# Token gather phase: staging of the gather row indices moved to VectorE, double-buffered by bin pair, with the GpSimd loop reshaped to two pairs a trip

A Trainium2 kernel in raw Bass, reviewed for correctness before it was run.

## The reference

~~~python
import numpy as np
import jax
import jax.numpy as jnp
def _softmax(x, axis=-1):
    return jax.nn.softmax(x, axis=axis)
def _gelu(x):
    return jax.nn.gelu(x, approximate=True)
def _silu(x):
    return jax.nn.silu(x)
def _sigmoid(x):
    return jax.nn.sigmoid(x)
def _layernorm(x, axis=-1, eps=1e-05):
    m = jnp.mean(x, axis=axis, keepdims=True)
    v = jnp.var(x, axis=axis, keepdims=True)
    return (x - m) / jnp.sqrt(v + eps)
def _scatter_add(tgt, idx, src, axis=0):
    return tgt.at[idx].add(src)
def _segment_sum(src, seg, n):
    return jax.ops.segment_sum(src, seg, n)
kernel_name = 'mk_vit_tower_postln_d1_tok_img768_r4_a96de0'
def setup_inputs(seed: int=0):
    np.random.seed(seed)
    _w = jnp.asarray
    def _rec_inputs():
        import jax
        import jax.numpy as jnp
        _rk = jax.random.key(seed)
        x = 7.57192e-06 + 1.00007 * jax.random.normal(jax.random.fold_in(_rk, 1), (64, 3, 518, 518), jnp.float32)
        return x
    x = _rec_inputs()
    def _L0_tok_setup():
        import jax, jax.numpy as jnp
        import numpy as np
        IMAGE_SIZE = 224
        NUM_CHANNELS = 3
        NUM_BINS = 16
        EMBED_DIM = 192
        FILTER_SIZE = 96
        CROP = 2 * FILTER_SIZE
        BIN_SIZE = CROP * CROP // NUM_BINS
        IN_FEATURES = NUM_CHANNELS * BIN_SIZE
        SEQ_LEN = NUM_BINS + 1
        def _sorted_radial_indices(H, W):
            y, x = np.meshgrid(np.arange(H), np.arange(W), indexing='ij')
            d = np.sqrt((x - W / 2.0) ** 2 + (y - H / 2.0) ** 2).reshape(-1)
            return jnp.asarray(np.argsort(d, kind='stable'))
        def _sinusoidal_pe(seq_len, d):
            pos = np.arange(seq_len)[:, None].astype(np.float32)
            div = np.exp(np.arange(0, d, 2).astype(np.float32) * (-np.log(10000.0) / d))
            pe = np.zeros((seq_len, d), dtype=np.float32)
            pe[:, 0::2] = np.sin(pos * div)
            pe[:, 1::2] = np.cos(pos * div)
            return jnp.asarray(pe)
        key = jax.random.key(seed)
        k1, k2, k3 = jax.random.split(key, 3)
        images = jax.random.normal(k1, (64, NUM_CHANNELS, IMAGE_SIZE, IMAGE_SIZE), dtype=jnp.float32)
        cls_token = jax.random.normal(k2, (1, 1, EMBED_DIM), dtype=jnp.float32)
        W = jax.random.normal(k3, (EMBED_DIM, IN_FEATURES), dtype=jnp.float32) * 0.02
        b = jnp.zeros((EMBED_DIM,), dtype=jnp.float32)
        return {'images': images, 'cls_token': cls_token, 'W': W, 'b': b}
    _L0_tok_all = _L0_tok_setup()
    _L0_tok_in = {k: v for k, v in _L0_tok_all.items() if k in ('cls_token', 'W', 'b')}
    del _L0_tok_all
    def _L0_attn_setup():
        import jax, jax.numpy as jnp
        import numpy as np
        NUM_HEADS = 12
        def _split_heads(x, N, S):
            return x.reshape(N, S, NUM_HEADS, -1).transpose(0, 2, 1, 3)
        key = jax.random.key(seed)
        ks = jax.random.split(key, 12)
        N, S, E, R, RM = (8, 256, 192, 96, 64)
        hd = E // NUM_HEADS
        s = 0.02
        return {'hidden_states': jax.random.normal(ks[0], (N, S, E), dtype=jnp.float32), 'U_Q': jax.random.normal(ks[1], (R, E), dtype=jnp.float32) * s, 'V_Q': jax.random.normal(ks[2], (E, R), dtype=jnp.float32) * s, 'U_K': jax.random.normal(ks[3], (R, E), dtype=jnp.float32) * s, 'V_K': jax.random.normal(ks[4], (E, R), dtype=jnp.float32) * s, 'U_V': jax.random.normal(ks[5], (R, E), dtype=jnp.float32) * s, 'V_V': jax.random.normal(ks[6], (E, R), dtype=jnp.float32) * s, 'bias_q': jax.random.normal(ks[7], (E,), dtype=jnp.float32) * s, 'bias_k': jax.random.normal(ks[8], (E,), dtype=jnp.float32) * s, 'bias_v': jax.random.normal(ks[9], (E,), dtype=jnp.float32) * s, 'M_U': jax.random.normal(ks[10], (hd, RM), dtype=jnp.float32) * 0.1, 'M_V': jax.random.normal(ks[11], (RM, hd), dtype=jnp.float32) * 0.1}
    _L0_attn_all = _L0_attn_setup()
    _L0_attn_in = {k: v for k, v in _L0_attn_all.items() if k in ('U_Q', 'V_Q', 'U_K', 'V_K', 'U_V', 'V_V', 'bias_q', 'bias_k', 'bias_v', 'M_U', 'M_V')}
    del _L0_attn_all
    def _L0_ffn_setup():
        import jax, jax.numpy as jnp
        import numpy as np
        N_EXPERTS = 8
        TOPK = 2
        B, S, H, F = (8, 512, 192, 768)
        key = jax.random.key(seed)
        ks = jax.random.split(key, 4)
        return {'hidden_states': jax.random.normal(ks[0], (B, S, H), dtype=jnp.float32), 'Wr': jax.random.normal(ks[1], (H, N_EXPERTS), dtype=jnp.float32) * 0.02, 'br': jnp.zeros((N_EXPERTS,), dtype=jnp.float32), 'Wfc': jax.random.normal(ks[2], (N_EXPERTS, H, F), dtype=jnp.float32) * 0.02, 'bfc': jnp.zeros((N_EXPERTS, F), dtype=jnp.float32), 'Wproj': jax.random.normal(ks[3], (N_EXPERTS, F, H), dtype=jnp.float32) * 0.02, 'bproj': jnp.zeros((N_EXPERTS, H), dtype=jnp.float32)}
    _L0_ffn_all = _L0_ffn_setup()
    _L0_ffn_in = {k: v for k, v in _L0_ffn_all.items() if k in ('Wr', 'br', 'Wfc', 'bfc', 'Wproj', 'bproj')}
    del _L0_ffn_all
    return {'x': x, 'L0_tok_cls_token': _L0_tok_in['cls_token'], 'L0_tok_W': _L0_tok_in['W'], 'L0_tok_b': _L0_tok_in['b'], 'L0_attn_U_Q': _L0_attn_in['U_Q'], 'L0_attn_V_Q': _L0_attn_in['V_Q'], 'L0_attn_U_K': _L0_attn_in['U_K'], 'L0_attn_V_K': _L0_attn_in['V_K'], 'L0_attn_U_V': _L0_attn_in['U_V'], 'L0_attn_V_V': _L0_attn_in['V_V'], 'L0_attn_bias_q': _L0_attn_in['bias_q'], 'L0_attn_bias_k': _L0_attn_in['bias_k'], 'L0_attn_bias_v': _L0_attn_in['bias_v'], 'L0_attn_M_U': _L0_attn_in['M_U'], 'L0_attn_M_V': _L0_attn_in['M_V'], 'L0_ffn_Wr': _L0_ffn_in['Wr'], 'L0_ffn_br': _L0_ffn_in['br'], 'L0_ffn_Wfc': _L0_ffn_in['Wfc'], 'L0_ffn_bfc': _L0_ffn_in['bfc'], 'L0_ffn_Wproj': _L0_ffn_in['Wproj'], 'L0_ffn_bproj': _L0_ffn_in['bproj']}
def reference(x, L0_tok_cls_token, L0_tok_W, L0_tok_b, L0_attn_U_Q, L0_attn_V_Q, L0_attn_U_K, L0_attn_V_K, L0_attn_U_V, L0_attn_V_V, L0_attn_bias_q, L0_attn_bias_k, L0_attn_bias_v, L0_attn_M_U, L0_attn_M_V, L0_ffn_Wr, L0_ffn_br, L0_ffn_Wfc, L0_ffn_bfc, L0_ffn_Wproj, L0_ffn_bproj):
    import jax
    import jax.numpy as jnp
    def _L0_tok_ref(images, cls_token, W, b):
        import jax, jax.numpy as jnp
        import numpy as np
        IMAGE_SIZE = 224
        NUM_CHANNELS = 3
        NUM_BINS = 16
        EMBED_DIM = 192
        FILTER_SIZE = 96
        CROP = 2 * FILTER_SIZE
        BIN_SIZE = CROP * CROP // NUM_BINS
        IN_FEATURES = NUM_CHANNELS * BIN_SIZE
        SEQ_LEN = NUM_BINS + 1
        def _sorted_radial_indices(H, W):
            y, x = np.meshgrid(np.arange(H), np.arange(W), indexing='ij')
            d = np.sqrt((x - W / 2.0) ** 2 + (y - H / 2.0) ** 2).reshape(-1)
            return jnp.asarray(np.argsort(d, kind='stable'))
        def _sinusoidal_pe(seq_len, d):
            pos = np.arange(seq_len)[:, None].astype(np.float32)
            div = np.exp(np.arange(0, d, 2).astype(np.float32) * (-np.log(10000.0) / d))
            pe = np.zeros((seq_len, d), dtype=np.float32)
            pe[:, 0::2] = np.sin(pos * div)
            pe[:, 1::2] = np.cos(pos * div)
            return jnp.asarray(pe)
        B, C, H, Wd = images.shape
        f = jnp.fft.fftshift(jnp.fft.fft2(images))
        y, x = jnp.meshgrid(jnp.arange(H), jnp.arange(Wd), indexing='ij')
        mask = (jnp.abs(x - Wd // 2) <= FILTER_SIZE) & (jnp.abs(y - H // 2) <= FILTER_SIZE)
        f = f * mask.astype(f.dtype)
        cy, cx = (H // 2, Wd // 2)
        f = f[:, :, cy - FILTER_SIZE:cy + FILTER_SIZE, cx - FILTER_SIZE:cx + FILTER_SIZE]
        power = jnp.abs(f).astype(jnp.float32)
        idx = _sorted_radial_indices(CROP, CROP)
        power_sorted = power.reshape(B, C, CROP * CROP)[:, :, idx]
        ps = power_sorted.reshape(B, C, NUM_BINS, BIN_SIZE)
        tokens = ps.transpose(0, 2, 1, 3).reshape(B, NUM_BINS, C * BIN_SIZE)
        tokens = jnp.einsum('bnf,ef->bne', tokens, W) + b
        cls = jnp.broadcast_to(cls_token, (B, 1, EMBED_DIM))
        tokens = jnp.concatenate([cls, tokens], axis=1)
        tokens = tokens + _sinusoidal_pe(SEQ_LEN, EMBED_DIM)[None]
        return tokens
    def _L0_attn_ref(hidden_states, U_Q, V_Q, U_K, V_K, U_V, V_V, bias_q, bias_k, bias_v, M_U, M_V):
        import jax, jax.numpy as jnp
        import numpy as np
        NUM_HEADS = 12
        def _split_heads(x, N, S):
            return x.reshape(N, S, NUM_HEADS, -1).transpose(0, 2, 1, 3)
        N, S, E = hidden_states.shape
        hd = E // NUM_HEADS
        scale = 1.0 / jnp.sqrt(jnp.asarray(hd, hidden_states.dtype))
        q = hidden_states @ V_Q @ U_Q + bias_q
        k = hidden_states @ V_K @ U_K + bias_k
        v = hidden_states @ V_V @ U_V + bias_v
        q = _split_heads(q, N, S)
        k = _split_heads(k, N, S)
        v = _split_heads(v, N, S)
        qm = jnp.einsum('bhsd,dr->bhsr', q, M_U)
        km = jnp.einsum('rd,bhtd->bhrt', M_V, k)
        attn = jnp.einsum('bhsr,bhrt->bhst', qm, km) * scale
        attn = jax.nn.softmax(attn, axis=-1)
        out = jnp.einsum('bhst,bhtd->bhsd', attn, v)
        out = out.transpose(0, 2, 1, 3).reshape(N, S, E)
        return out
    def _L0_ffn_ref(hidden_states, Wr, br, Wfc, bfc, Wproj, bproj):
        import jax, jax.numpy as jnp
        import numpy as np
        N_EXPERTS = 8
        TOPK = 2
        B, S, H, F = (8, 512, 192, 768)
        b, s, h = hidden_states.shape
        x = hidden_states.reshape(-1, h)
        logits = x @ Wr + br
        probs = jax.nn.softmax(logits, axis=-1)
        topk_w, topk_i = jax.lax.top_k(probs, TOPK)
        topk_w = topk_w / jnp.sum(topk_w, axis=-1, keepdims=True)
        out = jnp.zeros_like(x)
        for e in range(N_EXPERTS):
            w = jnp.sum(jnp.where(topk_i == e, topk_w, 0.0), axis=-1)
            he = jax.nn.gelu(x @ Wfc[e] + bfc[e], approximate=True) @ Wproj[e] + bproj[e]
            out = out + w[:, None] * he
        return out.reshape(b, s, h)
    h = _L0_tok_ref(x, L0_tok_cls_token, L0_tok_W, L0_tok_b)
    h = _layernorm(h + _L0_attn_ref(h, L0_attn_U_Q, L0_attn_V_Q, L0_attn_U_K, L0_attn_V_K, L0_attn_U_V, L0_attn_V_V, L0_attn_bias_q, L0_attn_bias_k, L0_attn_bias_v, L0_attn_M_U, L0_attn_M_V), axis=-1)
    h = _layernorm(h + _L0_ffn_ref(h, L0_ffn_Wr, L0_ffn_br, L0_ffn_Wfc, L0_ffn_bfc, L0_ffn_Wproj, L0_ffn_bproj), axis=-1)
    return h
_drawn_inputs = setup_inputs
def setup_inputs(seed=0):
    import zlib
    import numpy as np
    out = dict(_drawn_inputs(seed))
    spreads = {'L0_tok_b': (0.0, 2.0),
     'L0_ffn_br': (0.0, 0.1),
     'L0_ffn_bfc': (0.0, 0.4),
     'L0_ffn_bproj': (0.0, 0.1)}
    factors = {'L0_tok_cls_token': 3.532,
     'L0_attn_bias_q': 8.0,
     'L0_attn_bias_k': 200.0,
     'L0_attn_bias_v': 200.0}
    for name, (base, spread) in spreads.items():
        noise = np.random.default_rng([zlib.crc32(name.encode()), seed]).standard_normal(out[name].shape)
        drawn = base * np.exp(spread * noise) if base else spread * noise
        out[name] = jnp.asarray(drawn.astype(out[name].dtype))
    for name, factor in factors.items():
        out[name] = (out[name] * factor).astype(out[name].dtype)
    return out
~~~

## The kernel before

This version passed the check below.

Parts that the change does not touch are left out, as marked.

~~~python
from contextlib import ExitStack
import numpy as np
import concourse.bass as bass
from concourse import mybir
F32 = mybir.dt.float32
I32 = mybir.dt.int32
ALU = mybir.AluOpType
ACT = mybir.ActivationFunctionType
AXX = mybir.AxisListType.X
P = 128
N = 518
HALF = N // 2
KEEP = 96
NE = KEEP // 2 + 1
U = 4 * NE
V = 2 * NE
NL = 6
LEFT = [0, 129, 130, HALF, 388, 389]
FOLD = np.arange(1, P + 1)
FOLDED = [FOLD, HALF - FOLD, HALF + FOLD, N - FOLD]
B, C, E = 64, 3, 192
IMAGES = B * C
STAGE = 48
ROWS = V * 2 * V
BINS, BINSZ = 16, 2304
JC = BINSZ // P
EH = E // 2
S = BINS + 1
T = S * B
HEADS, HD, RANK, RM = 12, 16, 96, 64
HH = HEADS // 2
EXPERTS, FF = 8, 768
FC = FF // P
TILES = -(-T // P)
EPS = 1e-5
# ... lines 36 to 62 left out
def dft_phase(nc, d, scratch, weight, rows, ident, spare):
    LB = IMAGES * NL // P
    PRE = 3
    XB = 4
    assert LB % PRE == 0 and IMAGES % XB == 0 and STAGE % XB == 0
    STEPS = STAGE // XB
    STAGES = IMAGES // STAGE
    PARTS = 2 * V // NE
    EARLY = 8
    assert STAGES % 2 == 0 and PARTS < EARLY
    with ExitStack() as ctx:
        sb = lambda n, s: ctx.enter_context(nc.sbuf_tensor(n, s, F32))
        ps = lambda n: ctx.enter_context(nc.psum_tensor(n, [P, 512], F32))
        sem = lambda n: ctx.enter_context(nc.semaphore(n))
# ... lines 77 to 122 left out
        def _(sp):
# ... lines 124 to 138 left out
            for i in range(1, PRE):
                load_pre(i, i)
            sp.dma_start(ktab[:], d["ktab"]).then_inc(tables_in, 16)
            for m in range(LB):
                i = m % PRE
# ... lines 144 to 149 left out
                if m < XB:
                    load_image(m, m)
                    sp.dma_start(low[NL:, m, 0, :], d["left"]).then_inc(tables_in, 16)
                    sp.dma_start(low[0:NL, m, 1, :], d["left"]).then_inc(tables_in, 16)
            for i in range(PRE):
                sp.wait_ge(pre_out[i], 32 * (LB // PRE))
# ... lines 156 to 164 left out
            for dst, src in ((rows, "rows"), (ident, "ident")):
                sp.dma_start(dst[:], d[src]).then_inc(preloaded, 16)
            piece = JC * C * E // STEPS
            for s in range(STAGES):
# ... lines 169 to 198 left out
            for k in range(PARTS):
                flush(STAGES - 1, k + 1, slice(0, EARLY * XB))
                if EARLY + 1 + k < STEPS - 1:
                    refill(EARLY + 1 + k)
            sp.wait_ge(rooted, IMAGES)
            for k in range(PARTS):
                flush(STAGES - 1, k + 1, slice(EARLY * XB, STAGE))
# ... lines 206 to 209 left out
        def _(pe):
# ... lines 211 to 224 left out
            def row_transform(n, i, peeled):
# ... lines 226 to 228 left out
                for h in (1, 0):
                    for j in range(2):
                        q = 2 * h + j
                        for g in range(2):
                            for a in range(2):
                                mm = nc.tensor.matmul(
                                    parity(rows_ps[i][h][:, j * U:(j + 1) * U], g),
                                    fold_y[:, i, 2 * g + a, q * P:(q + 1) * P], ktab[:, 2 * g + a],
                                    start=a == 0, stop=a == 1)
                    mm.then_inc(rows_high if h else rows_low, 1)
            def steps(base, peeled):
                for j in range(XB):
# ... lines 241 to 244 left out
            def columns(base, j, peeled):
# ... lines 246 to 250 left out
                for t in range(2):
                    o = cols_ps[i][0:V, t * U:(t + 1) * U]
                    part = slice(t * V, (t + 1) * V)
                    nc.tensor.matmul(o, low[:, slot, 0, part], low[:, slot, 1], start=True, stop=False,
                                     skip_group_check=True)
                    for g in range(2):
                        for a in range(2):
                            mm = nc.tensor.matmul(parity(o, g), fold_x[:, i, 2 * g + a, part],
                                                  ktab[:, 2 * g + a], start=False, stop=g == 1 and a == 1,
                                                  skip_group_check=True)
                mm.then_inc(cols_done, 1)
            pe.wait_ge(tables_in, 16 * (1 + 2 * XB))
            steps(0, True)
            with pe.Fori(XB, IMAGES, XB) as base:
                steps(base, False)
            columns(IMAGES - XB, XB - 1, False)
        @block.vector
        def _(dve):
# ... lines 269 to 295 left out
            def steps(base, peeled, last):
                for j in range(XB):
# ... lines 298 to 300 left out
                    if not (peeled and j == 0):
                        combine(base + j - 1, j - 1, peeled and j - 1 < 2)
            fold_rows(0, 0, True)
            steps(0, True, False)
            with dve.Fori(XB, IMAGES - XB, XB) as base:
                steps(base, False, False)
            steps(IMAGES - XB, False, True)
            combine(IMAGES - 1, XB - 1, False)
        @block.scalar
        def _(act):
# ... lines 311 to 323 left out
            def copy_second(n, j, peeled):
                i = j % 2
                act.wait_ge(cols_done, n + 1)
                if not peeled:
                    act.wait_ge(parts_done, n - 1)
                src = cols_ps[i][0:V, U:2 * U].rearrange("p (t v) -> p t v", t=2)
                nc.scalar.copy(second[:, i].rearrange("p (t v) -> p t v", t=2), src[:, ::-1])\
                    .then_inc(second_copied, 1)
            def square(n, j, peeled):
# ... lines 333 to 339 left out
            def root(n, j, at):
                dst = mags[0:V, :, bass.ds(at, 1)] if not isinstance(at, int) else mags[0:V, :, at:at + 1]
                nc.scalar.activation(dst.rearrange("p r a -> p (r a)"), power2[:, j % 2], ACT.Sqrt)\
                    .then_inc(rooted, 1)
            def steps(base, peeled, entry=None, at=None):
                for j in range(XB):
                    if not (peeled and j < 2):
                        act.wait_ge(added, base + j - 1)
                    copy_high(base + j, j, peeled and j < 2)
                    if not (peeled and j < 2):
                        if entry is not None and j == 2 and entry >= 2:
                            act.wait_ge(stage_out[entry % 2], 16 * PARTS * (entry // 2))
                        root(base + j - 2, j - 2, at(j - 2))
# ... lines 353 to 355 left out
            for s in range(STAGES):
                first = s * STAGE
                place = lambda j, f=first: (f + j) % (2 * STAGE)
                steps(first, s == 0, s, place)
                with act.Fori(1, STEPS) as k:
                    off = k * XB + (s % 2) * STAGE
                    steps(k * XB + first, False, None, lambda j, o=off: o + j)
            n = IMAGES
            act.wait_ge(added, n - 1)
            root(n - 2, 0, (n - 2) % (2 * STAGE))
            copy_second(n - 1, 1, False)
            square(n - 1, 1, False)
            act.wait_ge(added, n)
            root(n - 1, 1, (n - 1) % (2 * STAGE))
        @block.gpsimd
        def _(pool):
            def add(n, j, peeled):
                i = j % 2
                pool.wait_ge(squared, n + 1)
                if not peeled:
                    pool.wait_ge(rooted, n - 1)
                ins = nc.gpsimd.tensor_tensor(power2[:, i].rearrange("p (w v) -> p w v", w=2),
                                              squares[:, i, :, 0:V], squares[:, i, ::-1, V:U], ALU.add)
                ins.then_inc(added, 1)
            for j in range(XB):
                add(j, j, j < 2)
            with pool.Fori(XB, IMAGES, XB) as base:
                for j in range(XB):
                    add(base + j, j, False)
GB = 16
NBG = B // GB
GROUPS = 2 * NBG
HS = HH * S
GC = GB * S
QP = 32
QI = P // QP
PAIRS = BINS // 2
SLICES = 3
SJ = JC // SLICES
def head_masks():
    f, r = np.arange(EH) // HD, np.arange(HS) // S
    of_head = (f[:, None] == np.arange(HH)).astype(np.float32)
    feat_feat = (f[:, None] == f).astype(np.float32)
    row_feat = (r[:, None] == f).astype(np.float32)
    return of_head, feat_feat, row_feat
def token_attention_phase(nc, d, scratch, weight, rows, ident, tables, h1, logits):
    with ExitStack() as ctx:
        sb = lambda n, s, t=F32: ctx.enter_context(nc.sbuf_tensor(n, s, t))
        sem = lambda n: ctx.enter_context(nc.semaphore(n))
        gathered = sb("gathered", [P, JC, 2 * IMAGES])
        rows_now = sb("rows_now", [P, SLICES, 2 * SJ], I32)
        code = sb("code", [EH, 2, S])
        tok_bias = sb("tok_bias", [EH, 2])
        cls = sb("cls", [EH, 2])
        offset = sb("offset", [EH, 2, S])
        pair_rows = sb("pair_rows", [P, E])
        tokens = sb("tokens", [EH, 2, S, B])
        down = sb("down", [EH, 3, 2, RANK])
        up = sb("up", [RANK, 3, E])
        bias = sb("bias", [EH, 3, 2])
        m_u = sb("m_u", [RM, EH])
        m_v = sb("m_v", [RM, EH])
        of_head = sb("of_head", [EH, HH])
        feat_feat = sb("feat_feat", [EH, EH])
        row_feat = sb("row_feat", [HS, EH])
        mixer = sb("mixer", [EH, EH])
        low_qk = sb("low_qk", [RANK, 2, P])
        low_v = sb("low_v", [RANK, S, B])
        q = sb("q", [EH, 2, P])
        qm = sb("qm", [EH, 2, B * S + QP])
        k = sb("k", [EH, 2, B, S])
        k_heads = sb("k_heads", [EH, 2, GB, HH, S])
        low_heads = sb("low_heads", [RANK, 2, GB, HH, S])
        v_heads = sb("v_heads", [HS, 2, GB, 2, EH])
        top = sb("top", [P, GROUPS, GB // QI, HH])
        total = sb("total", [P, GROUPS, GB // QI, HH])
        probs = sb("head_probs", [P, 2, GB // QI, HH, S])
        probs_t = sb("head_probs_t", [HS, 2, GB // QI, QI, QP])
        ones = sb("ones", [EH, EH])
        sq = sb("sq", [EH, 2, GC])
        rstd = sb("rstd", [EH, NBG, GC])
        zero = sb("zero", [P, E])
        bank = [ctx.enter_context(nc.psum_tensor(f"bank{i}", [P, 512], F32)) for i in range(8)]
        (weights_in, tables_in, zero_set, pad_set, ones_set, rows_copied, slices_begun, chunk_used, offset_done,
         pair_copied, turn_mm, tokens_done, mixer_mm, mixer_done, low_mm, low_qk_copied, low_v_copied, up_mm,
         up_copied, qm_mm, qm_copied, k_spread, low_spread, v_mm, v_copied, score_mm, top_done, shifted,
         exp_done, summed, inverted, weights_done, turned_mm, probs_copied, out_mm, residual_done, mean_mm,
         centred, sq_done, var_mm, var_read, rooted, rstd_done, normed, logits_mm, logits_done) = [
             sem(n) for n in (
                 "weights_in tables_in zero_set pad_set ones_set rows_copied slices_begun chunk_used offset_done "
                 "pair_copied turn_mm tokens_done mixer_mm mixer_done low_mm low_qk_copied low_v_copied up_mm up_copied "
                 "qm_mm qm_copied k_spread low_spread v_mm v_copied score_mm top_done shifted exp_done summed inverted "
                 "weights_done turned_mm probs_copied out_mm residual_done mean_mm centred sq_done var_mm var_read rooted "
                 "rstd_done normed logits_mm logits_done").split()]
        value_bank = (bank[0], bank[1], bank[6])
        chunk_in = [sem(f"chunk_in{j}") for j in range(JC)]
        loads = [(code, "code"), (tok_bias, "tok_b"), (cls, "cls"), (down, "down"), (up, "up"),
                 (bias, "bias"), (m_u, "m_u"), (m_v, "m_v"), (of_head, "of_head"),
                 (feat_feat, "feat_feat"), (row_feat, "row_feat")]
        width = lambda c: B if c == 0 else P
        at = lambda c: slice(0, 1) if c == 0 else slice(2 * c - 1, 2 * c + 1)
        flat = lambda a: a.rearrange("p s b -> p (s b)")
        wide = lambda a: a.rearrange("p (s b) -> p s b", b=B)
        images = lambda bg: slice(bg * GB, (bg + 1) * GB)
        of = lambda bg: slice(bg * GC, (bg + 1) * GC)
        block = ctx.enter_context(nc.Block())
        @block.sync
        def _(sp):
            for dst, src in loads:
                sp.dma_start(dst[:], d[src]).then_inc(weights_in, 16)
            for name, dst in tables.items():
                sp.dma_start(dst[:], d[name]).then_inc(tables_in, 16)
            sp.wait_ge(zero_set, 1)
            sp.dma_start(scratch["slots"].rearrange("(n p) e -> p n e", p=P),
                         zero[:].rearrange("p (n e) -> p n e", n=1).to_broadcast([P, NT, E]))\
                .then_inc(tables_in, 16)
            sp.wait_ge(tables_in, 16 * (len(tables) + 1))
        @block.gpsimd
        def _(pool):
            def pair(p, peeled):
                for c in range(SLICES):
                    if not peeled:
                        pool.wait_ge(chunk_used, (p - 1) * JC + (c + 1) * SJ)
                    src = rows[:, c * 2 * SJ:(c + 1) * 2 * SJ] if peeled else \
                        rows[:, bass.ds(p * (2 * JC) + c * 2 * SJ, 2 * SJ)]
                    nc.gpsimd.tensor_copy(rows_now[:, c], src).then_inc(rows_copied, 1)
                    pool.wait_ge(rows_copied, p * SLICES + c + 1)
                    pool.sem_inc(slices_begun, 1)
                    for j in range(SJ):
                        for n in range(2):
                            nc.gpsimd.indirect_dma_start(
                                gathered[:, c * SJ + j, n * IMAGES:(n + 1) * IMAGES], None, scratch["power"],
                                bass.IndirectOffsetOnAxis(ap=rows_now[:, c, 2 * j + n:2 * j + n + 1], axis=0))\
                                .then_inc(chunk_in[c * SJ + j], 16)
            pair(0, True)
            with pool.Fori(1, PAIRS) as p:
                pair(p, False)
        @block.tensor
        def _(pe):
            def multiply(p, j, acc):
                pe.wait_ge(chunk_in[j], 32 * p + 32)
                by_channel = gathered[:, j].rearrange("p (m c) -> p c m", c=C)
                for c in range(C):
                    mm = nc.tensor.matmul(acc, by_channel[:, c], weight[:, j, c], start=j == 0 and c == 0,
                                          stop=j == JC - 1 and c == C - 1)
                mm.then_inc(chunk_used, 1)
                return mm
            def turn(c):
                pe.wait_ge(pair_copied, c)
                for h in range(2):
                    mm = nc.tensor.matmul(bank[1][0:EH, h * P:(h + 1) * P], pair_rows[:, h * EH:(h + 1) * EH],
                                          ident[:], start=True, stop=True)
                mm.then_inc(turn_mm, 1)
            def low(c, first):
                n = width(0) if first else P
                pe.wait_ge(tokens_done, c + 1)
                if not first:
                    pe.wait_ge(low_v_copied, c)
                for x in range(3):
                    for h in range(2):
                        src = flat(tokens[:, h, 0:1]) if first else \
                            tokens[:, h].rearrange("p s b -> p (s b)")[:, bass.ds(c * P - B, P)]
                        mm = nc.tensor.matmul(bank[2][0:RANK, x * P:x * P + n], down[:, x, h], src,
                                              start=h == 0, stop=h == 1)
                mm.then_inc(low_mm, 1)
            def up_both(c, first):
                n = width(0) if first else P
                pe.wait_ge(low_qk_copied, c + 1)
                if not first:
                    pe.wait_ge(up_copied, c)
                for x in range(2):
                    for h in range(2):
                        mm = nc.tensor.matmul(bank[3][0:EH, (2 * x + h) * P:(2 * x + h) * P + n],
                                              up[:, x, h * EH:(h + 1) * EH], low_qk[:, x, 0:n],
                                              start=True, stop=True)
                mm.then_inc(up_mm, 1)
            def mix(c, first):
                n = width(0) if first else P
                pe.wait_ge(up_copied, c + 1)
                if not first:
                    pe.wait_ge(qm_copied, c)
                for h in range(2):
                    mm = nc.tensor.matmul(bank[4][0:EH, h * P:h * P + n], mixer[:], q[:, h, 0:n],
                                          start=True, stop=True)
                mm.then_inc(qm_mm, 1)
            def pair(p, first):
                acc = bank[0][:, 0:E]
                if not first:
                    pe.wait_ge(pair_copied, p)
                for j in range(JC):
                    mm = multiply(p, j, acc)
                    if j == 2 and not first:
# ... lines 548 to 552 left out
                    if j == 11:
                        mix(p, first)
            pe.wait_ge(weights_in, 16 * len(loads))
            nc.tensor.matmul(bank[5][0:EH, 0:EH], m_u[:], m_v[:], start=True, stop=True).then_inc(mixer_mm, 1)
            pe.wait_ge(mixer_done, 1)
            pair(0, True)
            with pe.Fori(1, PAIRS) as p:
                pair(p, False)
            turn(PAIRS)
            low(PAIRS, False)
            up_both(PAIRS, False)
            mix(PAIRS, False)
            def values(v):
                bg = v // 2
                pe.wait_ge(low_spread, bg + 1)
                for i in range(v % 2 * (GB // 2), (v % 2 + 1) * (GB // 2)):
# ... lines 569 to 571 left out
                    mm = nc.tensor.matmul(value_bank[n % 3][0:HS, i % 2 * E:(i % 2 + 1) * E],
                                          low_heads[:, bg % 2, i].rearrange("p h s -> p (h s)"), up[:, 2],
                                          start=True, stop=True)
                    if i % 2:
                        mm.then_inc(v_mm, 1)
            def scores(g):
# ... lines 578 to 581 left out
                for i in range(GB):
                    at_q, at_k = i % QI * QP, i // QI * HS
                    mm = nc.tensor.matmul(bank[2][at_q:at_q + QP, at_k:at_k + HS],
                                          qm[:, h, (bg * GB + i) * S:(bg * GB + i) * S + QP],
                                          k_heads[:, g % 2, i].rearrange("p h s -> p (h s)"),
                                          start=True, stop=True)
                mm.then_inc(score_mm, 1)
            def turned(g):
# ... lines 590 to 592 left out
                for c in range(GB // QI):
                    mm = nc.tensor.matmul(bank[3][0:HS, c * P:(c + 1) * P],
                                          probs[:, g % 2, c].rearrange("p h s -> p (h s)"), ident[:],
                                          start=True, stop=True)
                mm.then_inc(turned_mm, 1)
            def weighted(g):
# ... lines 599 to 603 left out
                for i in range(GB):
                    mm = nc.tensor.matmul(bank[4][0:EH, i * S:(i + 1) * S], v_heads[:, bg % 2, i, h],
                                          probs_t[:, g % 2, i // QI, i % QI, 0:S], start=True, stop=True)
                mm.then_inc(out_mm, 1)
            def mean(bg):
                pe.wait_ge(ones_set, 1)
                pe.wait_ge(residual_done, 2 * bg + 2)
                if bg:
# ... lines 612 to 624 left out
            def route(lo, hi):
# ... lines 626 to 631 left out
                mm.then_inc(logits_mm, 1)
            pe.wait_ge(pad_set, 2)
            pe.wait_ge(qm_copied, PAIRS + 1)
            scores(0)
            values(0)
            for g in range(GROUPS + 3):
# ... lines 638 to 646 left out
                if g == GROUPS + 1:
                    pe.wait_ge(tables_in, 16 * (len(tables) + 1))
                    route(0, GC // P)
                if g >= 4 and g % 2 == 0:
                    variance((g - 4) // 2)
            for bg in range(1, NBG):
                route(bg * GC // P, (bg + 1) * GC // P if bg < NBG - 1 else TILES)
        @block.scalar
        def _(act):
            def square(bg):
# ... lines 657 to 661 left out
                ins.then_inc(sq_done, 1)
            for c in range(PAIRS + 1):
                if c:
                    act.wait_ge(chunk_used, c * JC)
                    if c >= 2:
                        act.wait_ge(turn_mm, c - 1)
# ... lines 668 to 675 left out
            def spread_low(bg):
                if bg >= 2:
                    act.wait_ge(v_mm, (bg - 1) * (GB // 2))
                src = low_v[:, :, images(bg)].rearrange("p (o s) b -> p b o s", o=1)
                nc.scalar.copy(low_heads[:, bg % 2], src.to_broadcast([RANK, GB, HH, S]))\
                    .then_inc(low_spread, 1)
            def exp(g):
                act.wait_ge(shifted, g + 1)
                x = probs[:, g % 2].rearrange("p c h s -> p (c h s)")
                nc.scalar.activation(x, x, ACT.Exp).then_inc(exp_done, 1)
            act.wait_ge(low_v_copied, PAIRS + 1)
            spread_low(0)
            exp(0)
            for g in range(GROUPS):
                if g + 1 < GROUPS:
                    exp(g + 1)
                act.wait_ge(turned_mm, g + 1)
                if g >= 2:
                    act.wait_ge(out_mm, g - 1)
                nc.scalar.copy(probs_t[:, g % 2].rearrange("p c a q -> p (c a q)"), bank[3][0:HS, :])\
                    .then_inc(probs_copied, 1)
                if g % 2 == 0 and g // 2 + 1 < NBG:
                    spread_low(g // 2 + 1)
                if g >= 4 and g % 2 == 0:
                    square((g - 4) // 2)
            square(NBG - 2)
            def root(bg):
                act.wait_ge(var_read, bg + 1)
                nc.scalar.activation(rstd[:, bg], rstd[:, bg], ACT.Sqrt).then_inc(rooted, 1)
            for bg in range(NBG - 1):
                root(bg)
            square(NBG - 1)
            root(NBG - 1)
        @block.vector
        def _(dve):
            V_ = nc.vector
            V_.memset(ones[:], 1.0 / E).then_inc(ones_set, 1)
            V_.memset(h1[:, :, T:], 0.0).then_inc(pad_set, 1)
            V_.memset(zero[:], 0.0).then_inc(zero_set, 1)
            V_.memset(qm[:, :, B * S:], 0.0).then_inc(pad_set, 1)
            by_position = lambda a: a.rearrange("p (b s) -> p s b", s=S)
            dve.wait_ge(weights_in, 16 * len(loads))
            for h in range(2):
                V_.tensor_scalar(offset[:, h, 1:S], code[:, h, 1:S], tok_bias[:, h:h + 1], None, ALU.add)
                ins = V_.tensor_scalar(offset[:, h, 0:1], code[:, h, 0:1], cls[:, h:h + 1], None, ALU.add)
            ins.then_inc(offset_done, 1)
            dve.wait_ge(mixer_mm, 1)
            V_.scalar_tensor_tensor(out=mixer[:], in0=bank[5][0:EH, 0:EH], scalar=float(HD) ** -0.5,
                                    in1=feat_feat[:], op0=ALU.mult, op1=ALU.mult).then_inc(mixer_done, 1)
            dve.wait_ge(offset_done, 1)
            V_.tensor_copy(tokens[:, :, 0, :], offset[:, :, 0:1].to_broadcast([EH, 2, B])).then_inc(tokens_done, 1)
            for c in range(PAIRS + 1):
                n = width(c)
                if c:
                    dve.wait_ge(turn_mm, c)
                    for h in range(2):
                        o = offset[:, h, at(c)].rearrange("p (s o) -> p s o", o=1).to_broadcast([EH, 2, B])
                        ins = V_.tensor_tensor(tokens[:, h, at(c)], wide(bank[1][0:EH, h * P:(h + 1) * P]), o,
                                               ALU.add)
                    ins.then_inc(tokens_done, 1)
                dve.wait_ge(low_qk_copied, c + 1)
                V_.tensor_copy(low_v[:, at(c)], wide(bank[2][0:RANK, 2 * P:2 * P + n])).then_inc(low_v_copied, 1)
                dve.wait_ge(up_mm, c + 1)
                if c:
                    dve.wait_ge(qm_mm, c)
                for h in range(2):
                    V_.tensor_scalar(q[:, h, 0:n], bank[3][0:EH, h * P:h * P + n], bias[:, 0, h:h + 1], None,
                                     ALU.add)
                    ins = V_.tensor_scalar(k[:, h].rearrange("p b s -> p s b")[:, at(c)],
                                           wide(bank[3][0:EH, (2 + h) * P:(2 + h) * P + n]),
                                           bias[:, 1, h:h + 1], None, ALU.add)
                ins.then_inc(up_copied, 1)
                dve.wait_ge(qm_mm, c + 1)
                for h in range(2):
                    ins = V_.tensor_copy(by_position(qm[:, h, 0:B * S])[:, at(c)],
                                         wide(bank[4][0:EH, h * P:h * P + n]))
                ins.then_inc(qm_copied, 1)
            by_head = of_head[:].rearrange("p (o h q) -> p o h q", o=1, q=1).to_broadcast([EH, GB, HH, S])
            def spread_k(g):
                bg, h = divmod(g, 2)
                if g >= 2:
                    dve.wait_ge(score_mm, g - 1)
                v = k[:, h, images(bg)].rearrange("p b (o s) -> p b o s", o=1)
                V_.tensor_tensor(k_heads[:, g % 2], v.to_broadcast([EH, GB, HH, S]), by_head, ALU.mult)\
                    .then_inc(k_spread, 1)
            per_head = [P, GB // QI, HH, S]
            along = lambda a: a.rearrange("p c (h o) -> p c h o", o=1).to_broadcast(per_head)
            def less_top(g):
                dve.wait_ge(score_mm, g + 1)
                x = bank[2][:, 0:GB // QI * HS].rearrange("p (c h s) -> p c h s", c=GB // QI, h=HH)
# ... lines 766 to 804 left out
            def variance(bg):
                dve.wait_ge(var_mm, bg + 1)
                V_.tensor_scalar(rstd[:, bg], bank[7][0:EH, 0:GC], EPS, None, ALU.add).then_inc(var_read, 1)
            def norm(bg):
                dve.wait_ge(rooted, bg + 1)
# ... lines 810 to 815 left out
                ins.then_inc(normed, 1)
            dve.wait_ge(qm_copied, PAIRS + 1)
            spread_k(0)
            spread_k(1)
# ... lines 820 to 846 left out
NT = (2 * T - EXPERTS) // P + EXPERTS
SLOTS = NT * P
TG = 3
def routing_tables():
    before = np.triu(np.ones((P, P), np.float32), 1)
    count = np.arange(EXPERTS, dtype=np.float32)
    rows = {
        "counts": np.broadcast_to(count, (TILES, EXPERTS)),
        "limits": np.broadcast_to(P * np.arange(TILES, dtype=np.float32), (EXPERTS, TILES)),
        "upto": np.tril(np.ones((EXPERTS, EXPERTS), np.float32)),
        "tile_no": np.broadcast_to(np.arange(NT, dtype=np.float32)[:, None], (NT, EXPERTS)),
    }
    out = {n: np.ascontiguousarray(np.broadcast_to(a, (P,) + a.shape)) for n, a in rows.items()}
    valid = (np.arange(TILES)[None] * P + np.arange(P)[:, None] < T).astype(np.float32)
    out["valid"] = np.ascontiguousarray(np.repeat(valid[:, :, None], EXPERTS, 2))
    out["before"] = before
    return out
# ... lines 864 to 873 left out
def expert_phase(nc, d, h1, logits, ident, tables, scratch, rows, out):
    XT = 4
    assert NT % XT == 0 and TILES % TG == 0
    tile_rows = [min(P, T - t * P) for t in range(TILES)]
    RT = [P, TILES, EXPERTS]
    with ExitStack() as ctx:
        sb = lambda n, s, t=F32: ctx.enter_context(nc.sbuf_tensor(n, s, t))
        sem = lambda n: ctx.enter_context(nc.semaphore(n))
# ... lines 882 to 895 left out
        stat = sb("stat", [P, 10, TILES])
        slots = sb("slots", [P, 2, TILES], I32)
        owner_f = sb("owner_f", [P, NT])
        owner = sb("owner", [P, NT], I32)
        w_fc = sb("w_fc", [EH, XT, 2, FF])
        w_proj = sb("w_proj", [P, XT, FC, E])
# ... lines 902 to 906 left out
        bank = [ctx.enter_context(nc.psum_tensor(f"ebank{i}", [P, 512], F32)) for i in range(8)]
        (rows_mm, rows_copied, exp_in, exp_done, routed, rank_mm, placed,
         turn_mm, turned, base_mm, based, scattered, feat_mm, feat_copied, fc_mm, fc_act,
         proj_mm, proj_copied, chain, std_in, std_done, out_ready, out_left, ones_set, added) = [
             sem("e_" + n) for n in (
                 "rows_mm rows_copied exp_in exp_done routed rank_mm placed "
                 "turn_mm turned base_mm based scattered feat_mm feat_copied fc_mm fc_act "
                 "proj_mm proj_copied chain std_in std_done out_ready out_left ones_set added").split()]
# ... lines 915 to 920 left out
        def _(sp):
# ... lines 922 to 929 left out
            def load_rows(j, i):
                at = bass.ds(j, 1) if not isinstance(j, int) else slice(j, j + 1)
                src = scratch["slots"].rearrange("(n p) e -> n p e", p=P)[at]
                sp.dma_start(slot_rows[:, i], src.rearrange("a p e -> (a p) e")).then_inc(x_in[i], 16)
            def store(j, i):
                at = bass.ds(j, 1) if not isinstance(j, int) else slice(j, j + 1)
# ... lines 936 to 962 left out
        @block.gpsimd
        def _(pool):
            pool.wait_ge(placed, 1)
            for t in range(TILES):
                r = tile_rows[t]
                pool.wait_ge(rows_copied, t + 1)
                for k in range(2):
                    nc.gpsimd.indirect_dma_start(
                        scratch["slots"], bass.IndirectOffsetOnAxis(ap=slots[0:r, k, t:t + 1], axis=0),
                        rows[0:r, t], None).then_inc(scattered, 16)
            for i in range(XT):
                pool.wait_ge(y_out[i], 16 * (NT // XT))
            for t in range(TILES):
                r = tile_rows[t]
# ... lines 977 to 982 left out
        def _(pe):
            for t in range(TILES):
                if t >= 2:
                    pe.wait_ge(rows_copied, t - 1)
                for h in range(2):
                    mm = nc.tensor.matmul(bank[2 + t % 2][:, h * EH:(h + 1) * EH], h1[:, h, t * P:(t + 1) * P],
                                          ident[0:EH, 0:EH], start=True, stop=True)
                mm.then_inc(rows_mm, 1)
            pe.wait_ge(ones_set, 1)
            pe.wait_ge(routed, 1)
            both = picked[:].rearrange("p t e -> p (t e)")
# ... lines 994 to 1052 left out
        def _(act):
            act.wait_ge(exp_in, 1)
            nc.scalar.activation(probs[:], probs[:], ACT.Exp).then_inc(exp_done, 1)
            for t in range(TILES):
                act.wait_ge(rows_mm, t + 1)
                nc.scalar.copy(rows[:, t], bank[2 + t % 2][:, 0:E]).then_inc(rows_copied, 1)
            def gelu(j, i, peeled):
                q = i % 2
# ... lines 1061 to 1077 left out
        def _(dve):
            step = [0]
            def then(ins):
                step[0] += 1
                ins.then_inc(chain, 1)
                dve.wait_ge(chain, step[0])
            def spread(a, n, w):
                return a.rearrange("p (t o) -> p t o", o=1).to_broadcast([P, n, w])
# ... lines 1086 to 1088 left out
            V_ = nc.vector
            V_.memset(all_ones[:], 1.0).then_inc(ones_set, 1)
            then(V_.memset(ahead[:, 0], 0.0))
            then(V_.tensor_reduce(stat[:, 0], logits[:], AXX, ALU.max))
# ... lines 1093 to 1096 left out
            then(V_.tensor_tensor(probs[:], probs[:], tok(stat[:, 1]), ALU.mult))
            def best(src, onehot, value):
                then(V_.tensor_reduce(value, src, AXX, ALU.max))
                then(V_.tensor_tensor(far[:], src, tok(value), ALU.is_lt))
# ... lines 1101 to 1140 left out
            for t in range(TILES):
                dve.wait_ge(base_mm, t + 1)
                dve.wait_ge(rows_copied, t + 1)
                V_.tensor_tensor(acc[:, t], bank[6 + t % 2][:, 0:E], rows[:, t], ALU.add).then_inc(based, 1)
            def copy_features(j, q, peeled):
                dve.wait_ge(feat_mm, j + 1)
# ... lines 1147 to 1191 left out
def vit_tower(nc, d, out):
    scratch = {
        "power": nc.dram_tensor("power", [ROWS, IMAGES], F32).ap(),
        "left_cols": nc.dram_tensor("left_cols", [IMAGES, NL, U], F32).ap(),
        "left_rows": nc.dram_tensor("left_rows", [IMAGES, NL, U], F32).ap(),
        "slots": nc.dram_tensor("slot_rows_dram", [SLOTS, E], F32).ap(),
        "results": nc.dram_tensor("results_dram", [SLOTS, E], F32).ap(),
    }
    with ExitStack() as ctx:
        sb = lambda n, s: ctx.enter_context(nc.sbuf_tensor(n, s, F32))
# ... lines 1202 to 1206 left out
        with ExitStack() as until_tokens:
            weight = until_tokens.enter_context(nc.sbuf_tensor("weight", [P, JC, C, E], F32))
            rows = until_tokens.enter_context(nc.sbuf_tensor("rows", [P, BINS * JC], I32))
# ... lines 1210 to 1212 left out
def layout(x, L0_tok_cls_token, L0_tok_W, L0_tok_b, **w):
# ... lines 1214 to 1234 left out
    return {
# ... lines 1236 to 1247 left out
        "m_u": np.ascontiguousarray(np.tile(np.asarray(w["L0_attn_M_U"]).T, (1, HH))),
        "m_v": np.ascontiguousarray(np.tile(w["L0_attn_M_V"], (1, HH))),
# ... lines 1250 to 1260 left out
def kernel(**inputs):
# ... lines 1262 to 1265 left out
    for name, a in layout(**inputs).items():
        a = np.ascontiguousarray(a)
        arrays[f"in_{name}"] = a
        aps[name] = nc.dram_tensor(f"in_{name}", list(a.shape), mybir.dt.from_np(a.dtype),
                                   kind="ExternalInput").ap()
    out = nc.dram_tensor("tokens_out", [B, S, E], F32, kind="ExternalOutput").ap()
# ... lines 1272 to 1274 left out
~~~

## The change

The gather phase reads rows of `scratch["power"]` with indirect DMAs, whose row indices must sit at a fixed SBUF address inside the hardware loop. This version lets VectorE stage a whole pair's 36 indices in one of two halves of `rows_now`, ahead of need, so GpSimd spends its time on descriptor generation alone. GpSimd peels pairs 0 and 1 and then runs two pairs a trip, so each half has a static index. It still throttles on `chunk_used` by slices of six chunks before overwriting `gathered`.

~~~diff
--- before.py
+++ after.py
@@ -402,9 +402,9 @@
     with ExitStack() as ctx:
         sb = lambda n, s, t=F32: ctx.enter_context(nc.sbuf_tensor(n, s, t))
         sem = lambda n: ctx.enter_context(nc.semaphore(n))
         gathered = sb("gathered", [P, JC, 2 * IMAGES])
-        rows_now = sb("rows_now", [P, SLICES, 2 * SJ], I32)
+        rows_now = sb("rows_now", [P, 2, 2 * JC], I32)
         code = sb("code", [EH, 2, S])
         tok_bias = sb("tok_bias", [EH, 2])
         cls = sb("cls", [EH, 2])
         offset = sb("offset", [EH, 2, S])
@@ -435,15 +435,15 @@
         sq = sb("sq", [EH, 2, GC])
         rstd = sb("rstd", [EH, NBG, GC])
         zero = sb("zero", [P, E])
         bank = [ctx.enter_context(nc.psum_tensor(f"bank{i}", [P, 512], F32)) for i in range(8)]
-        (weights_in, tables_in, zero_set, pad_set, ones_set, rows_copied, slices_begun, chunk_used, offset_done,
+        (weights_in, tables_in, zero_set, pad_set, ones_set, rows_copied, gathers_begun, chunk_used, offset_done,
          pair_copied, turn_mm, tokens_done, mixer_mm, mixer_done, low_mm, low_qk_copied, low_v_copied, up_mm,
          up_copied, qm_mm, qm_copied, k_spread, low_spread, v_mm, v_copied, score_mm, top_done, shifted,
          exp_done, summed, inverted, weights_done, turned_mm, probs_copied, out_mm, residual_done, mean_mm,
          centred, sq_done, var_mm, var_read, rooted, rstd_done, normed, logits_mm, logits_done) = [
              sem(n) for n in (
-                 "weights_in tables_in zero_set pad_set ones_set rows_copied slices_begun chunk_used offset_done "
+                 "weights_in tables_in zero_set pad_set ones_set rows_copied gathers_begun chunk_used offset_done "
                  "pair_copied turn_mm tokens_done mixer_mm mixer_done low_mm low_qk_copied low_v_copied up_mm up_copied "
                  "qm_mm qm_copied k_spread low_spread v_mm v_copied score_mm top_done shifted exp_done summed inverted "
                  "weights_done turned_mm probs_copied out_mm residual_done mean_mm centred sq_done var_mm var_read rooted "
                  "rstd_done normed logits_mm logits_done").split()]
@@ -471,26 +471,26 @@
                 .then_inc(tables_in, 16)
             sp.wait_ge(tables_in, 16 * (len(tables) + 1))
         @block.gpsimd
         def _(pool):
-            def pair(p, peeled):
+            def pair(p, q, peeled):
+                pool.wait_ge(rows_copied, p + 1)
+                pool.sem_inc(gathers_begun, 1)
                 for c in range(SLICES):
                     if not peeled:
                         pool.wait_ge(chunk_used, (p - 1) * JC + (c + 1) * SJ)
-                    src = rows[:, c * 2 * SJ:(c + 1) * 2 * SJ] if peeled else \
-                        rows[:, bass.ds(p * (2 * JC) + c * 2 * SJ, 2 * SJ)]
-                    nc.gpsimd.tensor_copy(rows_now[:, c], src).then_inc(rows_copied, 1)
-                    pool.wait_ge(rows_copied, p * SLICES + c + 1)
-                    pool.sem_inc(slices_begun, 1)
-                    for j in range(SJ):
+                        pool.sem_inc(gathers_begun, 1)
+                    for j in range(c * SJ, (c + 1) * SJ):
                         for n in range(2):
+                            at_row = rows_now[:, q, 2 * j + n:2 * j + n + 1]
                             nc.gpsimd.indirect_dma_start(
-                                gathered[:, c * SJ + j, n * IMAGES:(n + 1) * IMAGES], None, scratch["power"],
-                                bass.IndirectOffsetOnAxis(ap=rows_now[:, c, 2 * j + n:2 * j + n + 1], axis=0))\
-                                .then_inc(chunk_in[c * SJ + j], 16)
-            pair(0, True)
-            with pool.Fori(1, PAIRS) as p:
-                pair(p, False)
+                                gathered[:, j, n * IMAGES:(n + 1) * IMAGES], None, scratch["power"],
+                                bass.IndirectOffsetOnAxis(ap=at_row, axis=0)).then_inc(chunk_in[j], 16)
+            pair(0, 0, True)
+            pair(1, 1, False)
+            with pool.Fori(1, PAIRS // 2) as step:
+                for q in range(2):
+                    pair(step * 2 + q, q, False)
         @block.tensor
         def _(pe):
             def multiply(p, j, acc):
                 pe.wait_ge(chunk_in[j], 32 * p + 32)
@@ -708,8 +708,14 @@
             root(NBG - 1)
         @block.vector
         def _(dve):
             V_ = nc.vector
+            def copy_scratch_rows(p):
+                if p >= 2:
+                    dve.wait_ge(chunk_used, (p - 1) * JC)
+                V_.tensor_copy(rows_now[:, p % 2], rows[:, p * 2 * JC:(p + 1) * 2 * JC]).then_inc(rows_copied, 1)
+            copy_scratch_rows(0)
+            copy_scratch_rows(1)
             V_.memset(ones[:], 1.0 / E).then_inc(ones_set, 1)
             V_.memset(h1[:, :, T:], 0.0).then_inc(pad_set, 1)
             V_.memset(zero[:], 0.0).then_inc(zero_set, 1)
             V_.memset(qm[:, :, B * S:], 0.0).then_inc(pad_set, 1)
@@ -725,8 +731,10 @@
             dve.wait_ge(offset_done, 1)
             V_.tensor_copy(tokens[:, :, 0, :], offset[:, :, 0:1].to_broadcast([EH, 2, B])).then_inc(tokens_done, 1)
             for c in range(PAIRS + 1):
                 n = width(c)
+                if 1 <= c < PAIRS - 1:
+                    copy_scratch_rows(c + 1)
                 if c:
                     dve.wait_ge(turn_mm, c)
                     for h in range(2):
                         o = offset[:, h, at(c)].rearrange("p (s o) -> p s o", o=1).to_broadcast([EH, 2, B])
~~~

## The check

The check is the build for the chip, then a run in the instruction-level simulator with its race detector on. The run must end, and the outputs must be finite and agree with the reference within bounds. The ways it can end:

A. it passes
B. a data race: two accesses to the same memory (SBUF, PSUM or DRAM) that nothing orders, a PSUM bank conflict among them
C. a semaphore race: a wait that different increments can meet, or an increment or clear that is not ordered with a wait and can change what the wait sees
D. deadlock or hang: instructions wait on each other for ever, whether the build finds the cycle, the simulator stops, or the run times out
E. NaN or inf turns up in an output or on the way
F. wrong values: finite, but they differ from the reference by more than the check allows
G. a read of memory that was never written or still holds another tile's data, or an access out of bounds
H. the build refuses the kernel: no space, an operand or instruction that the hardware rules do not allow, or a check of the builder such as low-precision accumulation
I. the chip stops the program with an error

## The review, before the run

Constants: PAIRS = 8, JC = 18, SLICES = 3, SJ = 6. `rows` is [128, 288] int32, and 8 pairs of 36 indices cover it exactly.

**`rows_now`, write before read.** VectorE writes half `p % 2` and increments `rows_copied` once per pair. Pairs 0 and 1 are copied at the top, and pairs 2..7 at c = 1..6 through `if 1 <= c < PAIRS - 1`. That is 8 increments from one in-order engine. GpSimd waits `rows_copied` ≥ `p + 1` before the first gather of pair p. Each value can be met only by copy p, so the wait is unambiguous.

**`rows_now`, overwrite while in flight.** This is the place that deserves the least trust, because the indices are read by asynchronous DMAs. Copy p reuses the half of pair p-2 and first waits `chunk_used` ≥ `(p - 1) * JC`. For p = 2 that is 18, so all of pair 0 has been multiplied; for p = 7 it is 108, so pairs 0..5 have been. Each multiply of pair p waits `chunk_in[j]` ≥ `32 * p + 32`, the full count of both gathers. The chain is gather complete, matmul, `chunk_used`, VectorE write. It also orders the two VectorE writes to one half.

**Deadlock.** At trip c VectorE now waits `chunk_used` ≥ 18c before `turn_mm` ≥ c. Reaching 18c needs the gathers of pairs 0..c-1, hence `rows_copied` ≥ c. Copies 0..c are already issued before trip c, one to spare. TensorE's pair c-1 also contains the projections of chunk c-1, the last being `mix` at j == 11. Their VectorE inputs all belong to trip c-1, which ends before the new wait. The multiplies j = 12..17 then need nothing more from VectorE. `turn(c)` needs `pair_copied` ≥ c, which ScalarE reaches only after `chunk_used` ≥ 18c, so the new wait adds no cycle. At startup the two copies wait on nothing.

**GpSimd trips.** `pair(0, 0, True)`, `pair(1, 1, False)`, then `Fori(1, 4)` gives p = 2..7 with q = p % 2. The three slice waits of pair 1 are 6, 12 and 18; of pair 7 they are 114, 120 and 126. These are the old thresholds, so reuse of `gathered` is guarded as before. Each wait is followed by a `sem_inc(gathers_begun, 1)`, as the old code did before its DMAs. No shown line waits on `gathers_begun`; an omitted use of the old name would be a build error, which is unlikely.

**Indices.** Before, slice c held `rows[p*36 + c*12 + 2*jj + n]`. Now j = 6c + jj and the element is `rows[p*36 + 2*j + n]`, the same number. The destination and semaphore use the same full j. The maximum of `2*j + n` is 35, in bounds.

**`rows` itself.** It is loaded in the earlier phase. The old GpSimd code read it here with no wait, and TensorE reads `weight` likewise, so the earlier phase must have waited for these loads before the block boundary. VectorE starts behind the same boundary. Nothing writes `rows` in this phase.

**Dtype.** VectorE computes in fp32, and integers are exact only below 2^24 (the Trainium skill, "VectorE: DVE Perf Modes"). Row numbers stay below ROWS = 98·2·98 = 19208, so the int32 copy is exact.

**Space.** `rows_now` grows from 144 to 288 bytes a partition. The phase's own tensors come to about 136 KB; with `weight` (41 KB), `h1`, `rows`, `token_rows`, `ident`, `logits` and the tables the total is about 199 KB. That is under the roughly 208 KiB usable.

**Descriptor load.** Pair 0 issues 36 gathers before the first `chunk_used` wait, exactly as before, so no more are in flight.

**Loop expressions.** `step * 2 + q` feeds waits of the affine form already used on `p` and `k`. PSUM use and numerics are untouched.

A 92%, B 2%, C 1%, D 2%, E 0.3%, F 0.7%, G 0.5%, H 1.3%, I 0.2%

Forecast: A

## The result

The version passed the check.

## Which parts matter

Each of these was run through the same check:

- the change without its part at lines 712 to 729 (from `V_.memset(ones[:], 1.0 / E).then_inc(ones_set, 1)`) of the kernel before: deadlocked ("DeadlockException: Deadlock detected! / simulate(): machine quiescent with 52 timeline(s) still parked — deadlock: /   core 0 I-2117: parked on SemWait { wait: SyncWait { sync_type: semaphore, id: 137, ant_name: Some("rows_copied"), wait_mode: sem_ge_imm, wait_value: Some(1), wait_reg: None }, receive_overhead_ns: 8 }")

## Why

The version passed, so the race detector reported no unordered access or wait in the simulated run. The argument below comes from the code, and the one run with a part left out confirms a single link of it.

**Supply of indices.** GpSimd now begins each pair with `pool.wait_ge(rows_copied, p + 1)`, and only VectorE increments that semaphore. The copies are pairs 0 and 1 before the loop, and pairs 2 to 7 at c = 1 to 6 through `if 1 <= c < PAIRS - 1`. That makes eight increments for eight waits. In code order, GpSimd's first instruction waits for 1, and the holder is VectorE's first instruction, `copy_scratch_rows(0)`, which waits for nothing.

The run without both VectorE inserts shows what the link carries. It deadlocked with a timeline parked on `rows_copied` at `wait_value: Some(1)`. That is GpSimd's first wait, at pair 0, with no increment left anywhere to meet it. It is a missing increment rather than a cycle. The message reports 52 parked timelines and prints only this one.

**Reuse of a half of `rows_now`.** Pair p shares its half with pair p-2, whose indirect DMAs read the indices asynchronously. Copy p first executes `dve.wait_ge(chunk_used, (p - 1) * JC)`. For p = 2 the value is 18, which means all chunks of pair 0 have been multiplied. Each multiply waits `pe.wait_ge(chunk_in[j], 32 * p + 32)`, the full count of its two gathers. When the wait passes, no DMA that reads the old half is still in flight. Waiting for `(p - 2) * JC` would let copy 2 overwrite pair 0's indices while its gathers may still read them (not run).

**The new wait does not close a cycle.** Trip c of VectorE stops at `chunk_used` ≥ 18c. TensorE reaches that count by the end of pair c-1, whose last interleaved piece, `mix(p, first)` at `if j == 11:`, waits for `up_copied` ≥ c. VectorE gives that in trip c-1, which precedes the new wait in its program. The gathers of pair c-1 need `rows_copied` ≥ c, and copies 0 to c have been issued by then.

Copying one pair further ahead in the same place would ask trip c for 18(c+1). TensorE cannot pass `mix` of pair c until trip c has raised `up_copied` to c+1, so `chunk_used` would stop at 18c+12 or earlier. VectorE would then wait for TensorE, and TensorE for VectorE (not run).

**Order on GpSimd.** `pair(0, 0, True)`, `pair(1, 1, False)` and three trips of `step * 2 + q` cover pairs 0 to 7 with q = p % 2, matching VectorE's `p % 2`. The slice waits on `chunk_used` keep their old values, so `gathered` is still protected.

**Values.** Element `p*36 + 2*j + n` of `rows` equals the old `p*36 + c*12 + 2*jj + n` with j = 6c + jj. Row numbers lie below 19208, so the VectorE copy of int32 is exact under the 2^24 limit that the Trainium skill's "VectorE: DVE Perf Modes" gives.

**Not settled.** No run removes the guard on the half, the `sem_inc` on `gathers_begun`, or the alternation of q. No visible line waits on `gathers_begun`, so what it contributes is not shown. Nothing shown measures whether the move saves time.

## On a chip

A simulator pass leaves timing open: the Trainium skill's "SBUF — State Buffer" says a VectorE copy in a 2-port mode keeps GpSimd from the shared port on which it writes DMA descriptors, so the new copies could delay the gathers. The ordering itself rests on semaphore waits in the code, which do not depend on that timing; no chip run is shown.

## The review in hindsight

The forecast was right. The step that decided it was the deadlock paragraph: it placed the new `chunk_used` ≥ 18c wait against what TensorE needs in pair c-1, named `mix` at j == 11 as the last such need, and saw that its inputs belong to trip c-1. The reuse argument, through `chunk_in` to `chunk_used` to the VectorE write, was also worked out with numbers (18 for p = 2, 108 for p = 7).

The run with the VectorE part left out agrees with the review's accounting: with none of its eight `rows_copied` increments, GpSimd's first wait can never pass.

One small gap remains. The review counted the `gathers_begun` increments as continuing the old habit and did not say what they are for; no run shown decides that.

## What to carry to other kernels

When staging of data moves from the consuming engine to another engine, count the new producer's increments against every consumer wait, the peeled trips included; here, leaving the producer out parked the consumer at its first wait.
For a double buffer read by asynchronous DMAs, trace the overwrite guard back to the DMAs' full completion count, not merely to their issue.
When a new wait enters an engine that also feeds the engine it waits for, check that everything the waiting engine itself must supply before that count is reached comes earlier in its own program.
